# A change to a kernel

A Trainium2 kernel in raw Bass. Each change is traced through the code before it is run; then its result is given, and at the end why.

## The inputs

From the reference program:

~~~python
kernel_name = 'mk_gnn_resnorm_d1_gnn_r8_dc64ba'
_drawn_inputs = setup_inputs
def setup_inputs(seed: int=0):
    np.random.seed(seed)
    _w = jnp.asarray
    def _rec_inputs():
        import jax
        import jax.numpy as jnp
        _gk = jax.random.key(seed)
        x = -0.001812 + 1 * jax.random.normal(jax.random.fold_in(_gk, 1), (12500, 32), jnp.float32)
        _s = jax.random.randint(jax.random.fold_in(_gk, 2), (200000,), 0, 12500, jnp.int32)
        _d = jax.random.randint(jax.random.fold_in(_gk, 3), (200000,), 0, 12500, jnp.int32)
        _loop = jnp.arange(12500, dtype=jnp.int32)
        src = jnp.concatenate([_s, _d, _loop])
        dst = jnp.concatenate([_d, _s, _loop])
        _o = jnp.argsort(dst, stable=True)
        src = src[_o]
        dst = dst[_o]
        edge_attr_10 = jax.random.uniform(jax.random.fold_in(_gk, 12), (412500, 10), jnp.float32, 0.0, 0.999998)
        edge_attr_3 = 0.00158508 + 0.999651 * jax.random.normal(jax.random.fold_in(_gk, 13), (412500, 3), jnp.float32)
        edge_weight = jax.random.uniform(jax.random.fold_in(_gk, 14), (412500,), jnp.float32, 0.0, 0.999997)
        return (x, src, dst, edge_attr_10, edge_attr_3, edge_weight)
    x, src, dst, edge_attr_10, edge_attr_3, edge_weight = _rec_inputs()
    def _L0_gnn_setup():
        import jax, jax.numpy as jnp
        import numpy as np
        SQRT3 = 3.0 ** 0.5
        def _mlp(emb, w1, w2):
            h = jax.nn.relu(emb @ w1 / jnp.sqrt(jnp.float32(w1.shape[0])))
            return h @ w2 / jnp.sqrt(jnp.float32(w2.shape[0]))
        key = jax.random.key(seed)
        ks = jax.random.split(key, 10)
        N, E = (1250, 20000)
        x = jax.random.normal(ks[0], (N, 32), jnp.float32)
        edge_src = jax.random.randint(ks[1], (E,), 0, N)
        edge_dst = jax.random.randint(ks[2], (E,), 0, N)
        edge_vec = jax.random.normal(ks[3], (E, 3), jnp.float32)
        emb = jax.random.uniform(ks[4], (E, 10), jnp.float32)
        norm = jax.random.uniform(ks[5], (E,), jnp.float32)
        fc1_w1 = jax.random.normal(ks[6], (10, 16), jnp.float32)
        fc1_w2 = jax.random.normal(ks[7], (16, 512), jnp.float32)
        fc2_w1 = jax.random.normal(ks[8], (10, 16), jnp.float32)
        fc2_w2 = jax.random.normal(ks[9], (16, 384), jnp.float32)
        return dict(x=x, edge_src=edge_src, edge_dst=edge_dst, edge_vec=edge_vec, emb=emb, norm=norm, num_nodes=N, fc1_w1=fc1_w1, fc1_w2=fc1_w2, fc2_w1=fc2_w1, fc2_w2=fc2_w2)
    _L0_gnn_all = _L0_gnn_setup()
    _L0_gnn_in = {k: v for k, v in _L0_gnn_all.items() if k in ('fc1_w1', 'fc1_w2', 'fc2_w1', 'fc2_w2')}
    del _L0_gnn_all
    return {'x': x, 'src': src, 'dst': dst, 'edge_attr_10': edge_attr_10, 'edge_attr_3': edge_attr_3, 'edge_weight': edge_weight, 'L0_gnn_fc1_w1': _L0_gnn_in['fc1_w1'], 'L0_gnn_fc1_w2': _L0_gnn_in['fc1_w2'], 'L0_gnn_fc2_w1': _L0_gnn_in['fc2_w1'], 'L0_gnn_fc2_w2': _L0_gnn_in['fc2_w2']}
def setup_inputs(seed=0):
    import zlib
    import numpy as np
    out = dict(_drawn_inputs(seed))
    spreads = {}
    factors = {}
    for name, (base, spread) in spreads.items():
        noise = np.random.default_rng([zlib.crc32(name.encode()), seed]).standard_normal(out[name].shape)
        drawn = base * np.exp(spread * noise) if base else spread * noise
        out[name] = jnp.asarray(drawn.astype(out[name].dtype))
    for name, factor in factors.items():
        out[name] = (out[name] * factor).astype(out[name].dtype)
    return out
~~~

## The kernel

This version passes the check below. Parts that the changes do not touch are left out, as marked.

~~~python
from contextlib import ExitStack
import concourse.bass as bass
from concourse import mybir
P = 128
G = 8
SUPER = P * G
WINDOW = 42
ROWS = 3 * WINDOW
C = 8
F = 32
H = 16
L1, L2 = 512, 384
PIECES = 6
KH = PIECES * H
KT = 128
W = 128
# ... lines 17 to 26 left out
def build_gnn_layer(nc, x, src, dst, emb_t, vec, weight, fc1_w1, fc1_w2, fc2_w1, fc2_w2, out):
    N = x.shape[0]
    E = src.shape[0]
    K1 = emb_t.shape[0]
    KE = PIECES * K1
    KS = 96
    assert KE <= KS
    CH = SUPER // P
    FULL = E // SUPER
    NS = FULL + (1 if E % SUPER else 0)
    REPEATED = NS * SUPER - E
    NB = 2 * -(-(N + WINDOW) // (2 * P))
    NW = -(-N // WINDOW)
    ACC = max(NB * P, NW * WINDOW) + WINDOW
    SCAN = -(-FULL // P)
    whole = N // NB
# ... lines 43 to 50 stand in the diff
        pat = "(s p t) -> s p t" if width == 1 else "(s p t) k -> s p (t k)"
        return flat.rearrange(pat, p=P, t=G)
    def last_rows(ap, width):
        flat = ap[E - SUPER:E] if width == 1 else ap[E - SUPER:E, :]
        pat = "(p t) -> p t" if width == 1 else "(p t) k -> p (t k)"
        return flat.rearrange(pat, t=G)
    src_rows, dst_rows, wgt_rows, vec_rows = rows(src, 1), rows(dst, 1), rows(weight, 1), rows(vec, 3)
    dst_row = dst[0:FULL * SUPER].rearrange("(s a e) -> s a e", a=1, e=SUPER)
    last_row = dst[E - SUPER:E].rearrange("(a e) -> a e", a=1)
    emb_cols = emb_t[:, 0:FULL * SUPER].rearrange("k (s c e) -> s k c e", c=CH, e=P)
    last_emb = emb_t[:, E - SUPER:E].rearrange("k (c e) -> k c e", c=CH)
# ... lines 62 to 80 left out
    with ExitStack() as ctx:
        def sb(name, shape, dt=F32):
            return ctx.enter_context(nc.sbuf_tensor(name, shape, dt))
        def sem(name):
            return ctx.enter_context(nc.semaphore(name))
        identity = sb("identity", [P, P])
        identity_bf = sb("identity_bf", [P, P], BF16)
# ... lines 88 to 92 left out
        w1 = sb("w1", [K1, 2 * H])
        w1_rest = sb("w1_rest", [K1, 2 * H])
        w1_parts = sb("w1_parts", [K1, 3, 2 * H], BF16)
        w1_stack = sb("w1_stack", [KS, 2 * H], BF16)
        w2_stack = sb("w2_stack", [KT, L1 + L2], BF16)
        base_i = sb("base_i", [1, NS], I32)
        span = sb("span", [P, 3, SCAN + 1])
        excess = sb("excess", [P, SCAN + 1])
        excess_low = sb("excess_low", [P, SCAN + 1])
        excess_one = sb("excess_one", [P, 1])
        excess_all = sb("excess_all", [P, 1])
        general = sb("general", [P, 1], I32)
# ... lines 105 to 112 stand in the diff
        dstb = sb("dstb", [ROWS, 2, SUPER], I32)
        row_shift = sb("row_shift", [ROWS, 1])
        off_row = sb("off_row", [ROWS, SUPER], BF16)
        hot_t = sb("hot_t", [ROWS, 2, SUPER], BF16)
        xw = sb("xw", [ROWS, 2, F], BF16)
        emb = sb("emb", [K1 * CH, 2, P])
        emb_rest = sb("emb_rest", [K1 * CH, P])
        emb_parts = sb("emb_parts", [K1 * CH, 2, 3, P], BF16)
        emb_stack = sb("emb_stack", [KS, 2, SUPER], BF16)
# ... lines 122 to 130 left out
        S = sb("S", [P, 2, G, 4 * C])
# ... lines 132 to 168 left out
        w2 = prods[0:H, xp:xp + L1 + L2]
        w2_turned = prods[0:H, xp + L1 + L2:xp + 2 * (L1 + L2)]
        w2_parts = prods[0:H, xp + 2 * (L1 + L2):xp + 2 * (L1 + L2) + 3 * (L1 + L2) // 2].bitcast(BF16).rearrange(
            "p (a w) -> p a w", a=3)
        x_rest = prods[:, 8 * UNIT:8 * UNIT + NB // 2 * F].rearrange("p (b f) -> p b f", f=F)
        w2_rest = nodes[0:H, :, :, :, :].rearrange("p a b c d -> p (a b c d)")[:, 0:L1 + L2]
        pw = ctx.enter_context(nc.psum_tensor("pw", [P, 2, G, W], F32))
        ph = ctx.enter_context(nc.psum_tensor("ph", [P, 512], F32))
# ... lines 177 to 183 stand in the diff
        q_near = p3[:, 3 * G * C:6 * G * C].rearrange("p (k t w) -> p k t w", k=3, t=G)
        r_near = p3[:, 6 * G * C:6 * G * C + 6 * G].rearrange("p (a t k) -> p a t k", a=2, k=3)
        st_ps = p1[:, 7 * G * C:8 * G * C]
        osum_ps = p1[:, 0:4 * G * C]
        th_ps = p1[:, 4 * G * C:6 * G * C]
        scat_ps = p1[0:F, 6 * G * C:6 * G * C + WINDOW]
        vs_t_ps = p2[:, 0:2 * P].rearrange("p (h e) -> p h e", h=2)
# ... lines 191 to 193 left out
        s_const = sem("s_const")
# ... lines 195 to 225 left out
        wgt_in = [sem(f"wgt_in{i}") for i in range(2)]
        late_in = [sem(f"late_in{i}") for i in range(2)]
        nodes_in = [[sem(f"nodes_in{i}{k}") for k in range(2)] for i in range(2)]
        gathers_begun = sem("gathers_begun")
        emb_a = sem("emb_a")
        emb_rest_done = sem("emb_rest_done")
# ... lines 232 to 240 stand in the diff
        parts_zero = sem("parts_zero")
        turns_begun = sem("turns_begun")
        shift_done = sem("shift_done")
        off_row_done = sem("off_row_done")
        hot_t_done = sem("hot_t_done")
        xd_mm = sem("xd_mm")
        sv_copied = sem("sv_copied")
# ... lines 248 to 299 left out
        class At:
            def __init__(self, b, d):
                self.b, self.par, self.half = b, d % 2, b + d // 2
                self.static = isinstance(b, int)
                self.d = d
            def n(self, per=1, more=0):
                return self.b * (2 * per) + (self.d * per + more)
            def k(self, per, more=0):
                return self.b * per + (per * (self.d // 2 + 1) + more)
            def upto(self, per, more):
                ahead = self.n(per, more)
                return min(ahead, per * NS) if self.static else ahead
# ... lines 312 to 315 left out
            def is_last(self):
                return self.static and 2 * self.b + self.d == NS - 1 and NS != FULL
        def wait(eng, semaphore, value):
            if isinstance(value, int) and value <= 0:
                return
            eng.wait_ge(semaphore, value)
# ... lines 322 to 349 left out
        def _(sp):
# ... lines 351 to 354 left out
            def stack_emb(a):
                p = a.par
                sp.wait_ge(emb_c, a.n(1, 1))
                wait(sp, hid_mm, a.before(2).n(1, 1))
                for g, part in enumerate((0, 1, 2, 0, 1, 0)):
                    sp.dma_start(emb_stack[K1 * g:K1 * g + K1, p, :].rearrange("k (c e) -> k c e", c=CH),
                                 emb_parts[:, p, part, :]).then_inc(stack_in[p], 16)
            def turn_hid(a, layer):
                p = a.par
                sp.wait_ge(hid_a, a.n(1, 1))
                sp.wait_ge(hid_b, a.n(1, 1))
                sp.wait_ge(hid_c, a.n(1, 1))
                wait(sp, filled[6 if layer else 3], a.before(2).n(1, 1))
                sp.sem_inc(turns_begun, 1)
                sp.dma_start_transpose(
                    hid_t[:, layer, p, :, :],
                    hid_parts[:, p, layer * G:layer * G + G, :].rearrange("e t k -> e (t k)")).then_inc(turned_in[layer][p], 16)
            def load_early(a, is_general):
# ... lines 373 to 382 left out
                sp.dma_start(dstb[:, p, :], every.broadcast_to([ROWS, SUPER])).then_inc(dstb_in[p], 16)
                wait(sp, xd_mm, two.n(1, 1))
# ... lines 385 to 387 left out
            sp.dma_start(w1[:, 0:H], fc1_w1).then_inc(s_w_in, 16)
            sp.dma_start(w1[:, H:2 * H], fc2_w1).then_inc(s_w_in, 16)
            for c in range(SCAN):
                n = min(P, FULL - c * P)
                sp.dma_start(scan[0:n, c, :], dst[c * P * SUPER:(c * P + n) * SUPER].rearrange("(s e) -> s e", e=SUPER)
                             ).then_inc(s_scan_in, 16)
            sp.dma_start(scan[0:1, SCAN, :], dst[E - SUPER:E].rearrange("(a e) -> a e", a=1)).then_inc(s_scan_in, 16)
            sp.wait_ge(s_const, 8)
# ... lines 396 to 418 left out
            def load_destinations(a, is_general):
# ... lines 420 to 426 left out
                sp.dma_start(late_base[:, p, :], first.broadcast_to([P, 1])).then_inc(late_in[p], 16)
# ... lines 428 to 434 left out
            for g, part in enumerate((0, 1, 2, 0, 1, 0)):
                sp.dma_start(w2_stack[H * g:H * g + H, :], w2_parts[:, part, :]).then_inc(s_stack, 16)
            for g, part in enumerate((0, 0, 0, 1, 1, 2)):
                sp.dma_start(w1_stack[K1 * g:K1 * g + K1, :], w1_parts[:, part, :]).then_inc(s_stack, 16)
# ... lines 439 to 446 left out
            def program(is_general):
                def body(at, i):
# ... lines 449 to 459 left out
                    zero, one, two, three = (stage(at, by, i) for by in (2, 1, 0, -1))
                    if one is not None and i != -1:
                        turn_hid(one, 0)
                    if zero is not None:
                        load_vectors(zero)
                        if i is None or i >= 0:
                            load_inverse(zero)
# ... lines 467 to 474 left out
                    if one is not None and i != -1:
                        turn_hid(one, 1)
# ... lines 477 to 487 left out
        def _(pool):
            nc.gpsimd.memset(identity[:, :], 0.0).then_inc(s_const, 1)
            nc.gpsimd.memset(identity_bf[:, :], 0.0).then_inc(s_const, 1)
            nc.gpsimd.iota(node_iota_i[:, :], pattern=[[1, WINDOW]], base=0, channel_multiplier=0).then_inc(s_const, 1)
            nc.gpsimd.iota(edge_iota_i[:, :], pattern=[[1, G]], base=0, channel_multiplier=G).then_inc(s_const, 1)
            nc.gpsimd.memset(xn[:, :, :], 0.0).then_inc(s_const, 1)
            nc.gpsimd.iota(third_i[:, :], pattern=[[-3, WINDOW]], base=-3, channel_multiplier=1).then_inc(s_const, 1)
            nc.gpsimd.memset(acc[:, 3 * vec_last if vec_rows_full == P - 1 else 0:3 * ER], 1.0).then_inc(s_const, 1)
            nc.gpsimd.memset(zeros[:, :], 0.0).then_inc(s_const, 1)
            pool.wait_ge(s_const, 8)
            for m in (identity, identity_bf):
                nc.gpsimd.affine_select(out=m[:, :], in_=m[:, :], compare_op=ALU.not_equal, fill=1.0, base=0,
# ... lines 500 to 505 stand in the diff
                p = a.par
                pool.wait_ge(vec_in[p], a.k(16))
                pool.wait_ge(inv_in[p], a.k(16))
                wait(pool, r_moved, a.n(1, -1))
                wait(pool, vr_done, a.n(1, -1))
                nc.gpsimd.tensor_tensor(r[:, p, :, :], vecs[:, p, :, :],
                                        inv_near[:, p, :].unsqueeze(2).broadcast_to([P, G, 3]), ALU.mult).then_inc(r_done, 1)
            def messages_scalar(a, windows, more):
# ... lines 514 to 518 left out
                nc.gpsimd.tensor_tensor(ends, th[:, :, :, :], late[:, p, :].unsqueeze(1).unsqueeze(3).broadcast_to(
                    [P, 2, G, C]), ALU.mult).then_inc(msg_done, 1)
            nc.gpsimd.memset(emb_stack[:, :, :], 0.0).then_inc(stacks_zero, 1)
            nc.gpsimd.memset(w1_stack[:, :], 0.0).then_inc(stacks_zero, 1)
            def along_first(a):
                p = a.par
                pool.wait_ge(r_done, a.n(1, 1))
                pool.wait_ge(sv_copied, a.n(4, 4))
                wait(pool, vdot_done, a.n())
                nc.gpsimd.tensor_tensor(vr[:, :, :, :], V[:, p, :, :, :],
                                        r[:, p, :, :].rearrange("p t k -> p k t").unsqueeze(3).broadcast_to(
                                            [P, 3, G, 2 * C]), ALU.mult).then_inc(vr_done, 1)
# ... lines 531 to 539 left out
            def emb_less_first(a):
                p = a.par
                pool.wait_ge(emb_a, a.n(1, 1))
                wait(pool, emb_c, a.n())
                nc.gpsimd.tensor_tensor(emb_rest[:, :], emb[:, p, :], emb_parts[:, p, 0, :], ALU.subtract
                                        ).then_inc(emb_rest_done, 1)
            def emb_less_second(a):
# ... lines 547 to 561 stand in the diff
                    nc.gpsimd.indirect_dma_start(
                        nodes[:, p, t, side, :], None, x_rows,
                        bass.IndirectOffsetOnAxis(ap=idx[:, p, side, t:t + 1], axis=0)
                    ).then_inc(nodes_in[p][side], 16)
            emb_less_first(At(0, 0))
            emb_less_second(At(0, 0))
            for h in range(2):
                half = xn[:, h * (NB // 2):(h + 1) * (NB // 2), :]
                parts = x_parts[:, h * (NB // 2):(h + 1) * (NB // 2), :, :]
                pool.wait_ge(x_cast, 4 * h + 1)
                nc.gpsimd.tensor_tensor(x_rest, half, parts[:, :, 0, :], ALU.subtract).then_inc(x_cast, 1)
                pool.wait_ge(x_cast, 4 * h + 3)
                nc.gpsimd.tensor_tensor(parts[:, :, 2, :], x_rest, parts[:, :, 1, :], ALU.subtract).then_inc(x_cast, 1)
# ... lines 575 to 581 left out
            def program(is_general):
                def body(at, i):
                    three_on, zero, one, two, four = (stage(at, by, i) for by in (3, 2, 1, 0, -2))
                    windows, more = (NW, 1) if is_general else (1, 0)
                    if zero is not None:
                        pool.wait_ge(idx_in[zero.par], zero.k(32 if is_general else 16))
                        wait(pool, sv_copied, zero.before(2).n(4, 4))
                        pool.sem_inc(gathers_begun, 1)
                        gathers(zero, 0, (0,))
                    if one is not None and i != -1:
                        directions(one)
                    if three_on is not None:
                        emb_less_first(three_on)
                    if two is not None:
                        along_rest(two)
                    if zero is not None:
                        gathers(zero, 0, (1,))
                    if two is not None:
                        along_last(two)
                    if four is not None:
# ... lines 602 to 614 stand in the diff
                        directions(one)
                    if one is not None:
                        along_first(one)
                    if zero is not None:
                        gathers(zero, 0, (7,))
                    if zero is not None and is_general:
                        pool.sem_inc(gathers_begun, 1)
                        gathers(zero, 1, range(G))
# ... lines 623 to 628 left out
        def _(act):
            def emb_first(a):
# ... lines 631 to 633 left out
                nc.scalar.activation(emb_parts[:, p, 0, :], emb[:, p, :], ACT.Copy).then_inc(emb_a, 1)
            def emb_second(a):
                act.wait_ge(emb_rest_done, a.n(1, 1))
                nc.scalar.activation(emb_parts[:, a.par, 1, :], emb_rest[:, :], ACT.Copy).then_inc(emb_b, 1)
            def row_shifts(a):
# ... lines 639 to 641 left out
                nc.scalar.activation(row_shift[:, :], dstb[:, p, 0:1], ACT.Identity, bias=row_node[:, 0:1],
                                     scale=-1.0).then_inc(shift_done, 1)
# ... lines 644 to 646 left out
                nc.scalar.activation(off_row[:, :], dstb[:, a.par, :], ACT.Square, bias=row_shift[:, 0:1]
                                     ).then_inc(off_row_done, 1)
            def hot_rows(a):
                act.wait_ge(off_row_done, a.n(1, 1))
                wait(act, xd_mm, a.before(2).n(1, 1))
                nc.scalar.activation(hot_t[:, a.par, :], off_row[:, :], ACT.Relu, bias=1.0, scale=-1.0
                                     ).then_inc(hot_t_done, 1)
# ... lines 654 to 659 stand in the diff
            def row_scalars(a, side, is_general):
                wait(act, psv_done, a.before(2).n(1, 1))
                wait(act, pc_done, a.before(2).n(1, 1))
                rows_in = rows_of(a, side, is_general)
                nc.scalar.activation(S[:, a.par, :, C * side:C * side + C], rows_in[:, :, 0:C], ACT.Copy
                                     ).then_inc(sv_copied, 1)
            def row_vectors(a, side, is_general):
                wait(act, pv_done, a.before(2).n(2, 2))
                wait(act, vr_done, a.before(2).n(1, 1))
                rows_in = rows_of(a, side, is_general)
# ... lines 670 to 699 stand in the diff
                nc.scalar.activation(vs_t[:, :, :], vs_t_ps, ACT.Copy).then_inc(vs_t_out, 1)
            def vectors_back(a):
                act.wait_ge(vs_back, a.n(1, 1))
                wait(act, po_done, a.n(2, -2))
                nc.scalar.activation(VT[:, a.par, :, :, :], vs, ACT.Copy).then_inc(vt_done, 1)
            def scalar_sums_out(a):
                act.wait_ge(st_sum, a.n(1, 1))
                wait(act, st_back, a.n())
                nc.scalar.activation(st_t[:, :], st_t_ps, ACT.Copy).then_inc(st_t_out, 1)
            def scalar_sums_back(a):
# ... lines 710 to 712 left out
                nc.scalar.activation(M[:, a.par, :, 0:C], st_ps.rearrange("p (t w) -> p t w", w=C), ACT.Copy
                                     ).then_inc(st_out, 1)
            def gate_sums_out(a):
                act.wait_ge(gates_sum, a.n(1, 1))
                wait(act, four_back, a.n())
                nc.scalar.activation(gates_t[:, :], gates_t_ps, ACT.Copy).then_inc(gates_t_out, 1)
            def out_sums_out(a):
                act.wait_ge(osum_sum, a.n(1, 1))
                wait(act, four_back, a.n())
                nc.scalar.activation(osum_t[:, :, :], osum_t_ps, ACT.Copy).then_inc(osum_t_out, 1)
# ... lines 723 to 726 left out
            def out_sums_back(a):
                act.wait_ge(four_back, a.n(1, 1))
                wait(act, msg_done, a.n(2))
                nc.scalar.activation(osum[:, :, :, :].rearrange("p k t w -> p (k t w)"), osum_ps, ACT.Copy
                                     ).then_inc(osum_out, 1)
            def keep_base(a):
                act.wait_ge(late_in[a.par], a.k(32))
                wait(act, hot_done, a.before(2).n(1, 1))
                nc.scalar.activation(late_base_f[:, a.par, :], late_base[:, a.par, :], ACT.Copy).then_inc(base_f_done, 1)
            def off_bases(a):
# ... lines 737 to 739 left out
                nc.scalar.activation(off_base[:, :], late_dst[:, p, :], ACT.Identity, bias=late_base_f[:, p, 0:1], scale=-1.0
# ... lines 741 to 747 left out
            def one_hot(a):
# ... lines 749 to 751 left out
                nc.scalar.activation(hot[:, p, :, :], off_hot[:, :, :], ACT.Relu, bias=1.0, scale=-1.0).then_inc(hot_done, 1)
            act.wait_ge(s_w_in, 64)
            def scaled(lo, hi, by, turned):
# ... lines 755 to 757 left out
                nc.scalar.activation(to, of, ACT.Copy, scale=by).then_inc(s_scaled, 1)
            scaled(0, 256, c1, False)
            scaled(256, 384, c1 * r3, True)
            scaled(384, L1, c1, False)
            scaled(L1, L1 + 256, c2, False)
            scaled(L1 + 256, L1 + 320, c2 * r3, False)
            scaled(L1 + 320, L1 + L2, c2, False)
            emb_first(At(0, 0))
            emb_second(At(0, 0))
            for h in range(2):
                half = xn[:, h * (NB // 2):(h + 1) * (NB // 2), :]
                parts = x_parts[:, h * (NB // 2):(h + 1) * (NB // 2), :, :]
                act.wait_ge(x_in, 16 * len(x_pieces))
                wait(act, x_cast, 4 * h)
                nc.scalar.activation(parts[:, :, 0, :], half, ACT.Copy).then_inc(x_cast, 1)
                act.wait_ge(x_cast, 4 * h + 2)
                nc.scalar.activation(parts[:, :, 1, :], x_rest, ACT.Copy).then_inc(x_cast, 1)
# ... lines 775 to 784 left out
            def clear_half(h):
                lo, hi = h * (ACC // 2), ACC if h else ACC // 2
                act.wait_ge(s_norm2, 3)
                nc.scalar.activation(acc[0:F, lo:hi], zeros[:, :].broadcast_to([F, hi - lo]), ACT.Copy).then_inc(acc_zero, 1)
            def program(is_general):
                def body(at, i):
# ... lines 791 to 798 left out
                    three_on, zero, one, two, three, four = (stage(at, by, i) for by in (3, 2, 1, 0, -1, -2))
                    turning = zero if i is None or i >= 0 else None
                    if is_general:
                        turning = None
# ... lines 803 to 810 left out
                    if marking is not None:
                        off_bases(marking)
                    if three_on is not None:
                        emb_second(three_on)
                    if three is not None:
                        scalar_sums_back(three)
# ... lines 817 to 830 stand in the diff
                        vector_sums_out(two)
                    if zero is not None:
                        hidden_second(zero)
                    if marking is not None:
# ... lines 835 to 845 stand in the diff
                        row_vectors(one, 0, is_general)
                    if i == 0:
                        clear_half(1)
                    if two is not None:
                        vectors_back(two)
                    if three is not None:
# ... lines 852 to 855 left out
            with act.If(flag == 0):
                program(False)
            with act.If(flag != 0):
                program(True)
            for g, (lo, hi) in enumerate(groups):
                act.wait_ge(spread, g + 1)
# ... lines 862 to 868 stand in the diff
            mm.then_inc(s_bases, 1)
            pe.wait_ge(s_general, 1)
            pe.wait_ge(s_stack, 16 * 2 * PIECES)
            flag = nc.tensor.value_load(general[0:1, 0:1], min_val=0, max_val=1)
# ... lines 873 to 890 stand in the diff
            columns = (384, 0, 256, 128, L1, L1 + 128, L1 + 256)
            def fill(a, kind, ring):
                layer = 1 if kind >= 4 else 0
                slot = (ring + kind) % 2
                pe.wait_ge(turned_in[layer][a.par], a.k(16))
                lo = columns[kind]
                for t in range(G):
                    mm = nc.tensor.matmul(pw[:, slot, t, :], hid_t[:, layer, a.par, t, :], w2_stack[:, lo:lo + W],
                                          start=True, stop=True)
                mm.then_inc(filled[kind], 1)
# ... lines 901 to 912 left out
            def vector_sums_rest(a):
# ... lines 914 to 916 left out
                for v in range(C):
                    mm = added(vs_t_ps[:, 1, :], pairs[:, v, :], v == 0, v == C - 1)
                mm.then_inc(vs_sum, 1)
# ... lines 920 to 930 left out
            def scalar_sums(a):
# ... lines 932 to 934 left out
                for u in range(2 * C):
                    mm = added(st_t_ps, prod_s[:, u, :, :, :].rearrange("p a t w -> p (a t w)"), u == 0, u == 2 * C - 1)
                mm.then_inc(st_sum, 1)
# ... lines 938 to 942 left out
            def gate_sums(a, beside):
                pe.wait_ge(pge_done, a.n(1, 1))
                pe.wait_ge(pgf_done, a.n(1, 1))
                if beside is not None:
                    pe.wait_ge(st_t_out, beside.n(1, 1))
                wait(pe, gates_t_out, a.n())
                for u in range(2 * C):
                    mm = added(gates_t_ps, prod_g[:, u, :, :, :].rearrange("p a t w -> p (a t w)"), u == 0, u == 2 * C - 1)
                mm.then_inc(gates_sum, 1)
            def out_sums(a):
                pe.wait_ge(po_done, a.n(2, 2))
                pe.wait_ge(gates_t_out, a.n(1, 1))
                for h in range(2):
                    for u in range(C):
                        mm = added(osum_t_ps[:, h, :], prod_o[:, u, 2 * h:2 * h + 2, :, :].rearrange("p k t w -> p (k t w)"),
                                   u == 0, u == C - 1)
                mm.then_inc(osum_sum, 1)
            def four_sums_turned(a, windows, more):
                pe.wait_ge(gates_t_out, a.n(1, 1))
                pe.wait_ge(osum_t_out, a.n(1, 1))
                pe.wait_ge(st_out, a.upto(1, 2))
# ... lines 964 to 967 left out
                for h in range(2):
                    mm = nc.tensor.transpose(osum_ps[:, h * P:(h + 1) * P], osum_t[:, h, :], identity[:, :])
                mm.then_inc(four_back, 1)
            def window(par):
                for t in range(G):
                    mm = nc.tensor.matmul(scat_ps, msg[:, t, 0:F], hot[:, par, t, :], start=(t == 0), stop=(t == G - 1))
                mm.then_inc(scat_mm, 1)
# ... lines 975 to 988 left out
            def program(is_general):
                windows, more = (NW, 1) if is_general else (1, 0)
                def body(at, i):
                    zero, one, two, three, four, five = (stage(at, by, i) for by in (2, 1, 0, -1, -2, -3))
                    if two is not None:
                        if four is not None:
                            pe.wait_ge(po_done, four.n(2, 2))
                        elif three is not None:
                            pe.wait_ge(pc_done, three.n(1, 1))
                        fill(two, 1, at.par)
                    if three is not None:
# ... lines 1000 to 1018 stand in the diff
                            pe.wait_ge(pc_done, two.n(1, 1))
                        else:
                            pe.wait_ge(pgf_done, three.n())
                        fill(three, 4, at.par)
                        if two is not None:
                            pe.wait_ge(psv_done, two.n(1, 1))
                        else:
                            pe.wait_ge(po_done, three.n(2))
                        fill(three, 5, at.par)
                    if two is not None:
                        scalar_sums(two)
# ... lines 1030 to 1035 stand in the diff
                        vector_sums_turned(two)
                    if one is not None:
                        if three is not None:
                            pe.wait_ge(pgf_done, three.n(1, 1))
                        elif two is not None:
                            pe.wait_ge(psv_done, two.n(1, 1))
                        fill(one, 0, 1 - at.par)
# ... lines 1043 to 1052 left out
            banks += [ph[:, :], p1[:, :], p2[:, :]]
            for lo, hi in groups:
                for b in range(lo, hi):
                    mm = nc.tensor.transpose(banks[b // per_bank][:, F * (b % per_bank):F * (b % per_bank) + F],
                                             acc[0:F, b:b + NB * (P - 1) + 1:NB], identity[0:F, 0:F])
                mm.then_inc(turn_acc, 1)
        @block.vector
        def _(dve):
# ... lines 1061 to 1068 left out
            done(nc.vector.tensor_tensor(w2_rest, w2_turned, w2_parts[:, 0, :], ALU.subtract))
            done(nc.vector.tensor_copy(w2_parts[:, 1, :], w2_rest))
            nc.vector.tensor_tensor(w2_parts[:, 2, :], w2_rest, w2_parts[:, 1, :], ALU.subtract).then_inc(s_parts, 1)
            done(nc.vector.tensor_copy(w1_parts[:, 0, :], w1[:, :]))
            done(nc.vector.tensor_tensor(w1_rest[:, :], w1[:, :], w1_parts[:, 0, :], ALU.subtract))
            done(nc.vector.tensor_copy(w1_parts[:, 1, :], w1_rest[:, :]))
            nc.vector.tensor_tensor(w1_parts[:, 2, :], w1_rest[:, :], w1_parts[:, 1, :], ALU.subtract).then_inc(s_parts, 1)
# ... lines 1076 to 1083 left out
            done(nc.vector.tensor_tensor(excess[:, :], span[:, 0, :], span[:, 2, :], ALU.subtract))
            done(nc.vector.tensor_scalar(excess[:, :], excess[:, :], -(WINDOW - 1.0), None, ALU.add))
            done(nc.vector.tensor_tensor(excess_low[:, :], span[:, 2, :], span[:, 1, :], ALU.subtract))
            done(nc.vector.tensor_tensor(excess[:, :], excess[:, :], excess_low[:, :], ALU.max))
            nc.vector.tensor_reduce(excess_one[:, :], excess[:, :], AX.X, ALU.max).then_inc(s_excess, 1)
            dve.wait_ge(s_const, 11)
            done(nc.vector.tensor_scalar(third[:, :], third_i[:, :], 0.0, -1.0, ALU.is_ge, ALU.mult))
            nc.vector.tensor_reduce(row_node[:, :], third[:, :], AX.X, ALU.add).then_inc(row_node_done, 1)
            nc.vector.tensor_copy(node_iota[:, :], node_iota_i[:, :]).then_inc(row_node_done, 1)
            done(nc.vector.tensor_scalar(fresh[:, :], edge_iota_i[:, :], float(REPEATED), None, ALU.is_ge))
# ... lines 1094 to 1112 left out
            def first_products(a, ring):
                p = a.par
                dve.wait_ge(filled[0], a.n(1, 1))
                dve.wait_ge(sv_copied, a.n(4, 4))
                wait(dve, vs_sum, a.n())
                wts = weights(a, 0, ring).rearrange("p t (u w) -> p t u w", w=C)
                nc.vector.tensor_tensor(
                    prod_v01.rearrange("p u k t w -> p k t u w"),
                    wts.unsqueeze(1).broadcast_to([P, 2, G, 2 * C, C]),
                    V[:, p, 0:2, :, :].unsqueeze(4).broadcast_to([P, 2, G, 2 * C, C]), ALU.mult).then_inc(pv_done, 1)
            def third_products(a, ring):
                wts = weights(a, 0, ring).rearrange("p t (u w) -> p t u w", w=C)
                nc.vector.tensor_tensor(
                    prod_v2.rearrange("p u t w -> p t u w"), wts,
                    V[:, a.par, 2, :, :].unsqueeze(3).broadcast_to([P, G, 2 * C, C]), ALU.mult).then_inc(pv_done, 1)
            def scalar_products(a, ring):
                dve.wait_ge(filled[1], a.n(1, 1))
                wait(dve, st_sum, a.n())
                nc.vector.tensor_tensor(
                    prod_s[:, :, 0, :, :].rearrange("p u t w -> p t u w"),
                    weights(a, 1, ring).rearrange("p t (u w) -> p t u w", w=C),
                    S[:, a.par, :, 0:2 * C].unsqueeze(3).broadcast_to([P, G, 2 * C, C]), ALU.mult).then_inc(pss_done, 1)
            def cross_products(a, ring):
                dve.wait_ge(filled[2], a.n(1, 1))
                wait(dve, sv_done, a.n())
                nc.vector.tensor_tensor(
                    prod_c, weights(a, 2, ring).rearrange("p t (w u) -> p t w u", w=C),
                    S[:, a.par, :, 0:2 * C].unsqueeze(2).broadcast_to([P, G, C, 2 * C]), ALU.mult).then_inc(pc_done, 1)
            def dot_products(a, ring):
# ... lines 1142 to 1144 left out
                nc.vector.tensor_tensor(
                    prod_s[:, :, 1, :, :].rearrange("p u t w -> p t u w"),
                    weights(a, 3, ring).rearrange("p t (u w) -> p t u w", w=C),
                    S[:, a.par, :, 2 * C:4 * C].unsqueeze(3).broadcast_to([P, G, 2 * C, C]), ALU.mult).then_inc(psv_done, 1)
# ... lines 1149 to 1152 left out
            def gate_products(a, half, ring):
# ... lines 1154 to 1157 left out
                nc.vector.tensor_tensor(
                    prod_g[:, :, half, :, :].rearrange("p u t w -> p t u w"),
                    weights(a, 4 + half, ring).rearrange("p t (u w) -> p t u w", w=C),
                    M[:, a.par, :, :].unsqueeze(3).broadcast_to([P, G, 2 * C, C]), ALU.mult
                ).then_inc((pge_done, pgf_done)[half], 1)
            def out_products_vector(a, ring):
# ... lines 1164 to 1166 left out
                nc.vector.tensor_tensor(
                    prod_o[:, :, 0:3, :, :].rearrange("p u k t w -> p k t u w"),
                    wts.unsqueeze(1).broadcast_to([P, 3, G, C, C]),
                    VT[:, a.par, :, :, :].unsqueeze(4).broadcast_to([P, 3, G, C, C]), ALU.mult).then_inc(po_done, 1)
            def out_products_scalar(a, ring):
                wts = weights(a, 6, ring)[:, :, 0:W // 2].rearrange("p t (u w) -> p t u w", w=C)
                nc.vector.tensor_tensor(
                    prod_o[:, :, 3, :, :].rearrange("p u t w -> p t u w"), wts,
                    M[:, a.par, :, 0:C].unsqueeze(3).broadcast_to([P, G, C, C]), ALU.mult).then_inc(po_done, 1)
            def unit(a):
                return r_near[:, a.par, :, :].rearrange("p t k -> p k t").unsqueeze(3).broadcast_to([P, 3, G, C])
# ... lines 1178 to 1180 left out
            def cross_along(a):
# ... lines 1182 to 1184 left out
                nc.vector.tensor_tensor(svr[:, :, :, :], sv[:, :, :].unsqueeze(1).broadcast_to([P, 3, G, C]),
                                        unit(a), ALU.mult).then_inc(svr_done, 1)
            def vt_dot_first(a):
                dve.wait_ge(vt_done, a.n(1, 1))
                wait(dve, m_vd, a.n())
                nc.vector.tensor_tensor(vtr[:, :, :, :], VT[:, a.par, :, :, :], unit(a), ALU.mult).then_inc(vtr_done, 1)
# ... lines 1191 to 1194 left out
            def q_first(a):
                dve.wait_ge(osum_out, a.n(1, 1))
                wait(dve, msg_done, a.n(2))
                nc.vector.tensor_tensor(q_near, osum[:, 3, :, :].unsqueeze(1).broadcast_to([P, 3, G, C]),
                                        unit(a), ALU.mult).then_inc(q_done, 1)
# ... lines 1200 to 1202 left out
            def messages_vector(a):
                dve.wait_ge(q_done, a.n(2, 2))
                dve.wait_ge(msg_done, a.n(2, 1))
                nc.vector.tensor_tensor(
                    msg[:, :, C:F].rearrange("p t (w k) -> p k t w", k=3), q_near,
                    msg[:, :, F:F + C].unsqueeze(1).broadcast_to([P, 3, G, C]), ALU.mult).then_inc(msg_done, 1)
# ... lines 1209 to 1211 left out
            def one_hot_of(par):
                return nc.vector.tensor_tensor(
                    hot[:, par, :, :], node_iota[:, :].unsqueeze(1).broadcast_to([P, G, WINDOW]),
                    rel[:, par, :].unsqueeze(2).broadcast_to([P, G, WINDOW]), ALU.is_equal)
            def one_hot(a):
# ... lines 1217 to 1220 left out
                nc.vector.tensor_scalar(rel_raw[:, :], late_dst[:, p, :], late_base_f[:, p, 0:1], None, ALU.subtract
# ... lines 1222 to 1226 left out
            def only_fresh(a):
                nc.vector.scalar_tensor_tensor(rel[:, a.par, :], rel_raw[:, :], 1.0, fresh[:, :], ALU.add,
                                               ALU.mult).then_inc(rel_kept, 1)
                dve.wait_ge(rel_kept, 1)
                nc.vector.tensor_scalar(rel[:, a.par, :], rel[:, a.par, :], -1.0, None, ALU.add).then_inc(rel_done, 1)
            def destinations_general(a):
# ... lines 1233 to 1235 left out
                if not a.is_last():
                    nc.vector.tensor_scalar(rel[:, p, :], late_dst[:, p, :], 0.0, None, ALU.subtract).then_inc(rel_done, 1)
                    return
                nc.vector.tensor_scalar(rel_raw[:, :], late_dst[:, p, :], 0.0, None, ALU.subtract).then_inc(rel_raw_done, 1)
# ... lines 1240 to 1245 left out
            def scatter_general(a):
# ... lines 1247 to 1249 left out
                with dve.Fori(0, NW) as w:
# ... lines 1251 to 1254 left out
                    nc.vector.tensor_scalar(rel[:, a.par, :], rel[:, a.par, :], -float(WINDOW), None,
# ... lines 1256 to 1258 left out
            def program(is_general):
                def body(at, i):
                    one, two, three, four = (stage(at, by, i) for by in (1, 0, -1, -2))
# ... lines 1262 to 1318 left out
            banks += [ph[:, :], p1[:, :], p2[:, :]]
# ... lines 1320 to 1323 left out
            def centred(g):
# ... lines 1325 to 1333 left out
                then(nc.vector.tensor_scalar(mean[:, lo:hi], mean[:, lo:hi], 1.0 / F, None, ALU.mult))
                then(nc.vector.tensor_tensor(part, part, mean[:, lo:hi].unsqueeze(2).broadcast_to([P, hi - lo, F]),
                                             ALU.subtract))
            def spread_of(g):
                lo, hi, part, squares = parted(g)
                then(nc.vector.tensor_tensor(squares, part, part, ALU.mult))
                then(nc.vector.tensor_reduce(var[:, lo:hi], squares, AX.X, ALU.add))
                nc.vector.tensor_scalar(var[:, lo:hi], var[:, lo:hi], 1.0 / F, EPS, ALU.mult, ALU.add).then_inc(spread, 1)
            def scaled_out(g):
# ... lines 1343 to 1345 left out
                nc.vector.tensor_tensor(part, part, mean[:, lo:hi].unsqueeze(2).broadcast_to([P, hi - lo, F]),
                                        ALU.mult).then_inc(normed, 1)
# ... lines 1348 to 1371 left out
~~~

## The check

Each version is built for the chip and then run in the instruction-level simulator with its race detector on. The run must end, and the outputs must be finite and agree with the reference within bounds. A version can fail by a data race, a semaphore race, a deadlock, NaN or inf, wrong values, a read of memory that it has not written, or a refusal by the build. The simulator fills memory that was never written with NaN and refuses most reads of bytes that still belong to an earlier tile.

## Change 1, to the kernel above

~~~diff
--- before.py
+++ after.py
@@ -43,8 +43,9 @@
     ER = 16 * -(-E // (16 * P))
     vec_rows_full, vec_last = E // ER, E % ER
     assert FULL >= 8 and NS <= 512 and SCAN <= 4 and 3 * ER <= ACC
-    c1 = 1.0 / (4.0 * 32.0 ** 0.5)
-    c2 = 1.0 / (4.0 * 4.0)
+    c1 = float(K1) ** -0.5 / (4.0 * 32.0 ** 0.5)
+    c2 = float(K1) ** -0.5 / (4.0 * 4.0)
+    below = 1.0 - 2.0 ** -8
     r3 = 3.0 ** 0.5
     def rows(ap, width):
         flat = ap[0:FULL * SUPER] if width == 1 else ap[0:FULL * SUPER, :]
@@ -105,8 +106,7 @@
         third_i = sb("third_i", [ROWS, WINDOW], I32)
         third = sb("third", [ROWS, WINDOW])
         row_node = sb("row_node", [ROWS, 1])
-        hid = sb("hid", [P, 2 * G, H])
-        hid_rest = sb("hid_rest", [P, 2 * G, H])
+        minus_bf = sb("minus_bf", [P, P], BF16)
         hid_parts = sb("hid_parts", [P, 2, 2 * G, KT], BF16)
         scan = sb("scan", [P, SCAN + 1, SUPER], I32)
         idx = sb("idx", [P, 2, 2, G], I32)
@@ -177,7 +177,7 @@
         p1 = ctx.enter_context(nc.psum_tensor("p1", [P, 512], F32))
         p2 = ctx.enter_context(nc.psum_tensor("p2", [P, 512], F32))
         p3 = ctx.enter_context(nc.psum_tensor("p3", [P, 512], F32))
-        hid_ps = ph[:, 0:G * 2 * H].rearrange("p (t h) -> p t h", h=2 * H)
+        hid_ps = ph[:, 0:G * 2 * H].rearrange("p (a h) -> p a h", h=H)
         xd_ps = ph[:, G * 2 * H:G * 2 * H + G * F].rearrange("p (t f) -> p t f", f=F)
         vs_ps = p3[:, 0:3 * G * C]
         vs = vs_ps.rearrange("p (k t w) -> p k t w", k=3, t=G)
@@ -232,9 +232,8 @@
         emb_b = sem("emb_b")
         emb_c = sem("emb_c")
         hid_mm = sem("hid_mm")
-        hid_done = sem("hid_done")
         hid_a = sem("hid_a")
-        hid_rest_done = sem("hid_rest_done")
+        hid_less = sem("hid_less")
         hid_b = sem("hid_b")
         hid_c = sem("hid_c")
         turned_in = [[sem(f"turned_in{l}{i}") for i in range(2)] for l in range(2)]
@@ -500,6 +499,7 @@
                                         pattern=[[-1, P]], channel_multiplier=1).then_inc(s_const, 1)
             pool.wait_ge(s_const, 10)
             nc.gpsimd.tensor_tensor(halves[:, :], identity[:, 0:P // 2], identity[:, P // 2:P], ALU.add).then_inc(s_const, 1)
+            nc.gpsimd.tensor_scalar(minus_bf[:, :], identity_bf[:, :], -1.0, None, ALU.mult).then_inc(s_const, 1)
             nc.gpsimd.memset(hid_parts[:, :, :, :], 0.0).then_inc(parts_zero, 1)
             nc.gpsimd.memset(w2_stack[:, :], 0.0).then_inc(parts_zero, 1)
             def directions(a):
@@ -547,15 +547,6 @@
                 pool.wait_ge(emb_b, a.n(1, 1))
                 nc.gpsimd.tensor_tensor(emb_parts[:, a.par, 2, :], emb_rest[:, :], emb_parts[:, a.par, 1, :], ALU.subtract
                                         ).then_inc(emb_c, 1)
-            def hid_less_first(a):
-                pool.wait_ge(hid_a, a.n(1, 1))
-                wait(pool, hid_c, a.n())
-                nc.gpsimd.tensor_tensor(hid_rest[:, :, :], hid[:, :, :], hid_parts[:, a.par, :, 0:H],
-                                        ALU.subtract).then_inc(hid_rest_done, 1)
-            def hid_less_second(a):
-                pool.wait_ge(hid_b, a.n(1, 1))
-                nc.gpsimd.tensor_tensor(hid_parts[:, a.par, :, KH - H:KH], hid_rest[:, :, :],
-                                        hid_parts[:, a.par, :, 3 * H:4 * H], ALU.subtract).then_inc(hid_c, 1)
             def gathers(a, side, tiles):
                 p = a.par
                 for t in tiles:
@@ -602,13 +593,11 @@
                         messages_scalar(four, windows, more)
                     if zero is not None:
                         gathers(zero, 0, (2,))
-                        hid_less_first(zero)
                         gathers(zero, 0, (3,))
                     if three_on is not None:
                         emb_less_second(three_on)
                     if zero is not None:
                         gathers(zero, 0, (4,))
-                        hid_less_second(zero)
                         gathers(zero, 0, (5,))
                         gathers(zero, 0, (6,))
                     if i == -1:
@@ -654,6 +643,7 @@
             def rows_of(a, side, is_general):
                 if side == 1 and not is_general:
                     act.wait_ge(xd_mm, a.n(1, 1))
+                    act.wait_ge(hid_mm, a.upto(1, 2))
                     return xd_ps
                 act.wait_ge(nodes_in[a.par][side], a.k(16 * G))
                 return nodes[:, a.par, :, side, :]
@@ -670,30 +660,23 @@
                 nc.scalar.activation(V[:, a.par, :, :, C * side:C * side + C],
                                      rows_in[:, :, C:F].rearrange("p t (u k) -> p k t u", k=3), ACT.Copy
                                      ).then_inc(sv_copied, 1)
-            def hidden_out(a, beside):
+            def parts_of(a):
+                return hid_parts[:, a.par, :, 0:KH].rearrange("p a (g h) -> p a g h", h=H)
+            def hid_of(copies):
+                return hid_ps.unsqueeze(2).broadcast_to([P, 2 * G, copies, H])
+            def hidden_first(a):
                 act.wait_ge(hid_mm, a.n(1, 1))
-                if beside is not None:
-                    act.wait_ge(xd_mm, beside.n(1, 1))
-                wait(act, hid_rest_done, a.n())
-                nc.scalar.activation(hid[:, :, :].rearrange("p (l t) h -> p t l h", l=2),
-                                     hid_ps.rearrange("p t (l h) -> p t l h", l=2), ACT.Relu,
-                                     scale=float(K1) ** -0.5).then_inc(hid_done, 1)
-            def i_first(a):
-                return a.static and a.b * 2 + a.d == 0
-            def hidden_first(a):
-                act.wait_ge(hid_done, a.n(1, 1))
                 for layer in range(2):
                     wait(act, turned_in[layer][a.par], a.before(2).k(16))
-                if i_first(a):
+                if a.static and a.b * 2 + a.d == 0:
                     act.wait_ge(parts_zero, 1)
-                parts = hid_parts[:, a.par, :, 0:KH].rearrange("p a (g h) -> p a g h", h=H)
-                nc.scalar.activation(parts[:, :, 0:3, :], hid[:, :, :].unsqueeze(2).broadcast_to([P, 2 * G, 3, H]),
-                                     ACT.Copy).then_inc(hid_a, 1)
+                nc.scalar.activation(parts_of(a)[:, :, 0:3, :], hid_of(3), ACT.Relu, scale=below).then_inc(hid_a, 1)
             def hidden_second(a):
-                parts = hid_parts[:, a.par, :, 0:KH].rearrange("p a (g h) -> p a g h", h=H)
-                act.wait_ge(hid_rest_done, a.n(1, 1))
-                nc.scalar.activation(parts[:, :, 3:5, :], hid_rest[:, :, :].unsqueeze(2).broadcast_to([P, 2 * G, 2, H]),
-                                     ACT.Copy).then_inc(hid_b, 1)
+                act.wait_ge(hid_less, a.n(2, 1))
+                nc.scalar.activation(parts_of(a)[:, :, 3:5, :], hid_of(2), ACT.Relu, scale=below).then_inc(hid_b, 1)
+            def hidden_third(a):
+                act.wait_ge(hid_less, a.n(2, 2))
+                nc.scalar.activation(parts_of(a)[:, :, 5, :], hid_ps, ACT.Relu).then_inc(hid_c, 1)
             def vector_sums_out(a):
                 act.wait_ge(vs_sum, a.n(1, 1))
                 wait(act, vs_back, a.n())
@@ -817,14 +800,13 @@
                     if four is not None:
                         out_sums_out(four)
                         tanh_out(four)
+                    if one is not None:
+                        row_scalars(one, 1, is_general)
+                        row_vectors(one, 1, is_general)
                     if zero is not None:
-                        hidden_out(zero, None if is_general else one)
+                        hidden_first(zero)
                     if four is not None:
                         out_sums_back(four)
-                    if one is not None:
-                        row_scalars(one, 1, is_general)
-                    if zero is not None:
-                        hidden_first(zero)
                     if turning is not None:
                         row_shifts(turning)
                     if two is not None:
@@ -835,11 +817,10 @@
                         off_hots(marking)
                     if two is not None:
                         scalar_sums_out(two)
+                    if zero is not None:
+                        hidden_third(zero)
                     if turning is not None:
                         off_rows(turning)
-                    if one is not None:
-                        row_vectors(one, 1, is_general)
-                    if turning is not None:
                         hot_rows(turning)
                     if one is not None:
                         row_scalars(one, 0, is_general)
@@ -862,7 +843,7 @@
                 nc.scalar.activation(var[:, lo:hi], var[:, lo:hi], ACT.Sqrt).then_inc(root_done, 1)
         @block.tensor
         def _(pe):
-            pe.wait_ge(s_const, 11)
+            pe.wait_ge(s_const, 12)
             pe.wait_ge(s_excess, 1)
             for c in range(SCAN):
                 mm = nc.tensor.matmul(p1[0:1, P * c:P * c + P], span[:, 2, c:c + 1], identity[:, :], start=True, stop=True)
@@ -873,18 +854,23 @@
             def hidden(a, is_general):
                 p = a.par
                 pe.wait_ge(stack_in[p], a.k(16 * PIECES))
-                wait(pe, hid_done, a.n())
-                if not is_general:
-                    wait(pe, sv_copied, a.n(4, -6))
+                wait(pe, hid_c, a.n())
+                by_tile = hid_ps.rearrange("p (l t) h -> p t l h", l=2)
                 for t in range(G):
-                    mm = nc.tensor.matmul(hid_ps[:, t, :], emb_stack[:, p, t:SUPER:G], w1_stack[:, :], start=True, stop=True)
+                    mm = nc.tensor.matmul(by_tile[:, t, :, :], emb_stack[:, p, t:SUPER:G], w1_stack[:, :], start=(t == 0),
+                                          stop=(t == G - 1))
                 mm.then_inc(hid_mm, 1)
+            def hidden_less(a, piece, made, is_general):
+                pe.wait_ge(made, a.n(1, 1))
+                slot = (0, 3)[piece]
+                nc.tensor.matmul(hid_ps, minus_bf[:, :], hid_parts[:, a.par, :, slot * H:slot * H + H], start=False,
+                                 stop=True, skip_group_check=True).then_inc(hid_less, 1)
             def dst_rows_made(a):
                 p = a.par
                 pe.wait_ge(hot_t_done, a.n(1, 1))
                 pe.wait_ge(xw_in[p], a.k(16))
                 wait(pe, sv_copied, a.n(4, -2))
-                pe.wait_ge(hid_done, a.n(1, 1))
+                pe.wait_ge(hid_c, a.n(1, 1))
                 for t in range(G):
                     mm = nc.tensor.matmul(xd_ps[:, t, :], hot_t[:, p, t:SUPER:G], xw[:, p, :], start=True, stop=True)
                 mm.then_inc(xd_mm, 1)
@@ -1000,19 +986,22 @@
                         scalar_sums_turned(three, None if five is None else five.n(windows, windows + more))
                     if four is not None:
                         out_sums(four)
+                    if one is not None and not is_general:
+                        dst_rows_made(one)
                     if zero is not None:
                         hidden(zero, is_general)
                     if two is not None:
                         pe.wait_ge(pv_done, two.n(2, 2))
                         fill(two, 2, at.par)
-                    if one is not None and not is_general:
-                        dst_rows_made(one)
                     if four is not None:
                         four_sums_turned(four, windows, more)
                     if two is not None:
                         vector_sums(two, four)
                         pe.wait_ge(pss_done, two.n(1, 1))
                         fill(two, 3, at.par)
+                    if zero is not None:
+                        hidden_less(zero, 0, hid_a, is_general)
+                    if two is not None:
                         vector_sums_rest(two)
                     if three is not None:
                         if two is not None:
@@ -1030,6 +1019,8 @@
                     if three is not None:
                         pe.wait_ge(pge_done, three.n(1, 1))
                         fill(three, 6, at.par)
+                    if zero is not None:
+                        hidden_less(zero, 1, hid_b, is_general)
                     if four is not None:
                         scatter(four, is_general)
                     if two is not None:
~~~

### Trace

1. The hunks in order:
 - `c1`, `c2` gain `K1**-0.5`; `below = 1 - 2**-8` is new.
 - SBUF `hid`, `hid_rest` go; `minus_bf` [128,128] bf16 comes.
 - `hid_ps` is viewed as `(a h)`, 16 groups of 16, still `ph` columns 0..255; `xd_ps` keeps columns 256..511 of that bank.
 - Semaphores `hid_done`, `hid_rest_done` go; `hid_less` comes.
 - Pool makes `minus_bf`, twelfth `s_const`; `hid_less_first/second` go with their waits.
 - `rows_of` also waits `hid_mm`.
 - ACT: `hidden_first`, `hidden_second`, `hidden_third` read `hid_ps`; `row_vectors(one, 1)` and `hidden_first` move earlier.
 - PE waits `s_const` 12; `hidden` writes strided with one start; `hidden_less` is new; `dst_rows_made(one)` moves before `hidden(zero)`.

2. Scaling. The old code applied `scale=float(K1)**-0.5` in the Relu; that factor is positive, so it commutes with Relu and now sits in `c1` and `c2`. All six `scaled` calls use c1 or c2. The result is equal up to rounding.

3. Constants. `minus_bf` reads `identity_bf` after `pool.wait_ge(s_const, 10)`: eight first increments, then two from the affine selects. `halves` is 11 and `minus_bf` 12. PE waits 12, so its read is covered. DVE still waits 11, which is met before `minus_bf` is made. Does DVE need 12? Its printed reads, `third_i`, `node_iota_i` and `edge_iota_i`, come from the first eight increments. Both late increments are on one engine, as for `parts_zero`, whose value 1 is awaited for the first of two memsets. GpSimd has no PSUM operand here. Off-diagonal values become -0.0, harmless.

4. Written bits. `hidden` uses `start=(t == 0)`. Tile 0 clears the bits of all 512 columns on four quadrants, then writes columns 0..15 and 128..143. Tile 1 has start off and meets clear bits at 16..31 and 144..159, so it overwrites; tile 7 ends at 112..127 and 240..255. All 256 columns are now set. As the Trainium skill's PSUM page states, a later matmul without the start flag adds only where the bit is set. Can anything clear them before `hidden_less`? `dst_rows_made` has `start=True` in the same bank, which would destroy the sum. PE order is now `dst_rows_made(one)`, `hidden(zero)`, fills in `pw`, `hidden_less(zero, 0)`, more fills, `hidden_less(zero, 1)`, and only then the next body's `dst_rows_made`. No other printed write inside this window targets `ph`. Clearing bits leaves old data readable, so `xd_ps` survives `hidden(zero)` for ACT.

5. Layout. `by_tile[:, t, :, :]` is [128,2,16], 32 columns, against `w1_stack` [96,32] with columns (layer, h). Group a = layer*8+t agrees with `hid_parts[:, p, layer * G:layer * G + G, :]` in `turn_hid`. The output has 3 dims and the moving operand 2, with equal element counts; the Trainium skill does not say whether a builder objects. `hidden_less` has `hid_ps` [128,16,16] and `hid_parts` slot [128,16,16], 256 columns, bf16 against bf16, within 512. Its start is off and it names `skip_group_check=True`.

6. Arithmetic. The matmul gives `minus_bf.T @ part` = -part exactly. For h > 0 the first part is bf16(h*(1-2^-8)). Rounding to 8 significant bits is off by at most about 2^-8/(1+2^-8), and (1-2^-8)(1+2^-8) < 1, so part <= h and the residual stays nonnegative; Relu does not cut it. The residual is at most about 2^-7 h, after the second about 2^-14 h, and the third is rounded to about 2^-22 h. The subtraction of neighbouring values is exact in fp32. For h < 0 every part is 0 and nothing changes. Slots 0..2, 3..4, 5 match the w2 stack order (0,1,2,0,1,0). `slot = (0, 3)[piece]` picks the first copy of each.

7. Bank `ph` between PE and ACT. Take one = tile j, zero = tile j+1. `dst_rows_made(j)` waits `sv_copied` 4j-2. ACT still does side 1 scalars, side 1 vectors, side 0 scalars, side 0 vectors, so 4(j-1)+2 = 4j-2 is exactly both `xd_ps` reads of tile j-1. It also waits `hid_c` j+1, the last ACT read of tile j's `hid_ps`. `hidden(j+1)` follows on PE and waits `hid_c` j+1. The dropped `sv_copied` wait was a.n(4,-6) = 4(j+1)-6 = 4j-2, the value just awaited by `dst_rows_made(j)`.
 ACT then reads `xd_ps` after `xd_mm` j+1 and `hid_mm` a.upto(1,2) = j+2, that is, after `hidden(j+1)`. At the end, upto gives NS, which is reached. Could `hidden_less(zero, 0)` write during the `xd_ps` reads? It waits `hid_a`, incremented by `hidden_first`, which stands after both reads in ACT's strict FIFO. That closes for a detector that honours this order.
 Then `hid_less` 2(j+1)+1, `hid_b`, `hid_less` 2(j+1)+2, `hid_c` alternate strictly. For tile 0: 1, then 2; for tile 5: 11, 12; for the last tile NS-1: 2NS-1, 2NS.

8. First tile. `hidden_first` waits `parts_zero` 1, the memset of `hid_parts`; Pool issues it before `w2_stack`'s. `dst_rows_made` has no `one` for tile 0, and `hid_c` value 0 is skipped. General program: no `xd_ps` access, and `hidden` waits `hid_c`, so the dropped wait is unneeded.

9. `hid_parts` reuse. `hidden_first` waits both `turned_in` layers of tile a-2, as before. `turn_hid` waits `hid_a`, `hid_b`, `hid_c`, and all three are still raised once per tile, now all by ACT.

10. Deadlock. ACT's `row_scalars(one, 1)` needs `hidden(zero)`. PE reaches it after `out_sums(four)`, whose `po_done` and `gates_t_out` stem from earlier work. `dst_rows_made(one)` needs `hot_t_done` from ACT's previous body. ACT's moved `row_vectors` waits `pv_done` and `vr_done` of tile j-2, finished in earlier bodies.
 `hidden_less(zero, 0)` needs `hid_a`, which precedes `out_sums_back(four)` and `vector_sums_out(two)`, so the later `vs_sum` is not needed by it. `hidden_second` follows `vector_sums_out(two)`, whose `vs_sum` comes from `vector_sums_rest`, next on PE and ahead of the `hid_b` wait.
 `hidden_third` follows `scalar_sums_out(two)`; PE has `scalar_sums(two)` before `hidden_less(zero, 1)`. Between them PE needs `pge_done(three)`, which rests on `M` of three, from `scalar_sums_back(three)`, earlier on ACT. `vectors_back(two)` comes after `hidden_third`, and its `vector_sums_turned(two)` is after `hidden_less` on PE. No cycle is visible; part of DVE's body is left out.

11. Removed Pool waits. `hid_less_first/second` also paced Pool, but the gathers have their own `sv_copied` wait and `emb_less_second` waits `emb_b`. No printed reader of `hid` or `hid_done` remains. The ACT broadcast [128,16,3,16] read from PSUM is a legal read, its output is bf16 in SBUF, and space shrinks.

12. The riskiest access is the accumulating `hidden_less` in the bank shared with `xd_ps`. It is closed by `dst_rows_made(one)` standing before `hidden(zero)`, with `start=(t == 0)`, and by the `hid_a` wait. What is left is the builder's view of the strided group and of the mixed-rank operands. The forecast is that the version passes.

Verdict before the run: it passes the check (chance of passing: 80 in 100).

### Result

The version passed the check. It also gave the right result on a Trainium2 chip.

## Why change 1 passed

A near version failed with a data race:

~~~text
PsumBankConflict: PSUM bank conflict (core 0): Activation READ(ph) and the earlier PE WRITE(ph) both use PSUM bank 4, partitions 0-31, and nothing orders them: the earlier instruction is PE instruction #30 and engine Activation is only synchronized with PE instructions through #22.
Prior Instruction I-4292 :  PE Matmult out=[dt.float32@ph_set+112:[[512, 128], [128, 2], [1, 16]]] in=[dt.bfloat16@w1_stack_set:[[32, 96], [1, 32]], dt.bfloat16@emb_stack_set+1031:[[2048, 96], [8, 128]]] start_tensor_calc=False stop_tensor_calc=True tile_size=(128, 128) tile_position=(0, 0)  update:S[hid_mm]++1
[cut]
~~~

From that version to this one:

~~~diff
--- before.py
+++ after.py
@@ -644,4 +644,5 @@
                 if side == 1 and not is_general:
                     act.wait_ge(xd_mm, a.n(1, 1))
+                    act.wait_ge(hid_mm, a.upto(1, 2))
                     return xd_ps
                 act.wait_ge(nodes_in[a.par][side], a.k(16 * G))
~~~

The tightest place is bank `ph`, which holds both `hid_ps` and `xd_ps`. PE now issues `dst_rows_made(one)` and directly afterwards `hidden(zero)`, while ACT reads `xd_ps` on side 1. `xd_mm` alone shows only that `dst_rows_made` has finished; `act.wait_ge(hid_mm, a.upto(1, 2))` makes ACT wait for `hidden(zero)` too.

The near version lacks that line. Its message names the write: `ph_set+112` with `update:S[hid_mm]++1`, the last of eight `hidden` matmuls. ACT is ordered only through PE #22, and 22 + 8 = 30, so #22 is likely the last `dst_rows_made` matmul. The reader is likely an `xd_ps` read in `row_scalars` or `row_vectors`. The columns differ, but the bank is the same; the PSUM page puts the hazard at bank and quadrant.

The later PE writes are held as well. `hidden_less` waits for `hid_a`, which `hidden_first` raises after both side 1 reads, and the next `dst_rows_made` waits for `hid_c` and `sv_copied`. The order `dst_rows_made`, `hidden`, `hidden_less` also keeps a `start=True` from clearing the written bits before the subtractions, and `below` keeps each residual nonnegative under Relu.

The trace in hindsight. The forecast was right. Step 7 decided it: for tile j the read waits for `xd_mm` j+1 and `hid_mm` j+2, capped at NS, and `hid_a` holds back the first subtraction. The `hid_mm` wait is exactly what the near version lacks, though step 12 ranked the accumulating `hidden_less` as the riskiest access. Step 5 left open whether the builder takes the strided output and operands of unequal rank; the pass settles that. Step 10 rested partly on left-out DVE lines; the pass shows no deadlock in the simulated run. The general program's path is likely not exercised by it.

To carry over. When PE work is reordered so that a second matmul group writes a PSUM bank right after the group a reader waits for, check that the reader also waits for the second group, or the second group for the reader, even at disjoint columns. If a later matmul accumulates with `start=False`, check that no `start=True` in that bank falls between.
